# A change to a kernel

A Trainium2 kernel in raw Bass. Each change is traced through the code before it is run; then its result is given, and at the end why.

## The inputs

From the reference program:

~~~python
kernel_name = 'mk_xattn_seq_d1_seqx_r4_8824ba'
_drawn_inputs = setup_inputs
def setup_inputs(seed: int=0):
    np.random.seed(seed)
    _w = jnp.asarray
    def _rec_inputs():
        import jax
        import jax.numpy as jnp
        _rk = jax.random.key(seed)
        x = -0.000719 + 1.001 * jax.random.normal(jax.random.fold_in(_rk, 1), (8, 512, 320), jnp.float32)
        _lenS = 512 - jax.random.randint(jax.random.fold_in(_rk, 7), (8,), 0, max(1, 512 // 4) + 1, jnp.int32)
        _lenS2 = 64 - jax.random.randint(jax.random.fold_in(_rk, 8), (8,), 0, max(1, 64 // 4) + 1, jnp.int32)
        _ctx_2048P = jax.random.normal(jax.random.fold_in(_rk, 11), (8, 16, 512), jnp.float32)
        _ctx_2048c = jax.random.dirichlet(jax.random.fold_in(_rk, 511), 0.3 * jnp.ones((16,), jnp.float32), (8, 64))
        _ctx_2048t = jnp.einsum('bsk,bkd->bsd', _ctx_2048c, _ctx_2048P)
        _ctx_2048t = _ctx_2048t * jax.lax.rsqrt(jnp.mean(jnp.square(_ctx_2048t)) + 1e-12) * 0.953939
        ctx_2048 = 0.00257118 + 0.99863 * (_ctx_2048t + 0.3 * jax.random.normal(jax.random.fold_in(_rk, 611), (8, 64, 512), jnp.float32))
        fside_S_0 = jax.random.uniform(jax.random.fold_in(_rk, 12), (512,), jnp.float32, 0.0, 0.999706)
        return (x, ctx_2048, fside_S_0)
    x, ctx_2048, fside_S_0 = _rec_inputs()
    def _L0_xattn_setup():
        import jax, jax.numpy as jnp
        import numpy as np
        HEADS = 20
        NUM_TOKENS = 4
        IP_SCALE = 1.0
        SEM_SCALE = 0.5
        RESCALE = 1.0
        EPS = 1e-12
        def _l2norm(x, axis=-1):
            n = jnp.sqrt(jnp.sum(x * x, axis=axis, keepdims=True))
            return x / jnp.maximum(n, EPS)
        key = jax.random.key(seed)
        ks = jax.random.split(key, 10)
        B, S, C = (2, 256, 320)
        T, E = (81, 512)
        inp = {'hidden_states': jax.random.normal(ks[0], (B, S, C), jnp.float32), 'encoder_hidden_states': jax.random.normal(ks[1], (B, T, E), jnp.float32), 'spatial_mask': jax.random.uniform(ks[2], (S,), jnp.float32), 'W_q': jax.random.normal(ks[3], (C, C), jnp.float32) * C ** (-0.5), 'W_k': jax.random.normal(ks[4], (E, C), jnp.float32) * E ** (-0.5), 'W_v': jax.random.normal(ks[5], (E, C), jnp.float32) * E ** (-0.5), 'W_k_ip': jax.random.normal(ks[6], (E, C), jnp.float32) * E ** (-0.5), 'W_v_ip': jax.random.normal(ks[7], (E, C), jnp.float32) * E ** (-0.5), 'W_out': jax.random.normal(ks[8], (C, C), jnp.float32) * C ** (-0.5), 'b_out': jnp.zeros((C,), jnp.float32)}
        return inp
    _L0_xattn_all = _L0_xattn_setup()
    _L0_xattn_in = {k: v for k, v in _L0_xattn_all.items() if k in ('W_q', 'W_k', 'W_v', 'W_k_ip', 'W_v_ip', 'W_out', 'b_out')}
    del _L0_xattn_all
    return {'x': x, 'ctx_2048': ctx_2048, 'fside_S_0': fside_S_0, 'L0_xattn_W_q': _L0_xattn_in['W_q'], 'L0_xattn_W_k': _L0_xattn_in['W_k'], 'L0_xattn_W_v': _L0_xattn_in['W_v'], 'L0_xattn_W_k_ip': _L0_xattn_in['W_k_ip'], 'L0_xattn_W_v_ip': _L0_xattn_in['W_v_ip'], 'L0_xattn_W_out': _L0_xattn_in['W_out'], 'L0_xattn_b_out': _L0_xattn_in['b_out']}
def setup_inputs(seed=0):
    import zlib
    import numpy as np
    out = dict(_drawn_inputs(seed))
    spreads = {'L0_xattn_b_out': (0.0, 0.1)}
    factors = {}
    for name, (base, spread) in spreads.items():
        noise = np.random.default_rng([zlib.crc32(name.encode()), seed]).standard_normal(out[name].shape)
        drawn = base * np.exp(spread * noise) if base else spread * noise
        out[name] = jnp.asarray(drawn.astype(out[name].dtype))
    for name, factor in factors.items():
        out[name] = (out[name] * factor).astype(out[name].dtype)
    return out
~~~

## The kernel

This version passes the check below. Parts that the changes do not touch are left out, as marked.

~~~python
import math
from contextlib import ExitStack
import concourse.bass as bass
from concourse import mybir
F32 = mybir.dt.float32
F32R = mybir.dt.float32r
ALU = mybir.AluOpType
ACT = mybir.ActivationFunctionType
AX_X = mybir.AxisListType.X
P = 128
HEADS = 20
NIP = 4
SEM_SCALE = 0.5
EPS = 1e-12
GROUP = 4
DMA = 16
class Batch:
    def __init__(self, number=None, step=None, place=0):
        self.number, self.step, self.place = number, step, place
        self.parity = (number if step is None else 1 + place) % 2
    def count(self, per_batch, extra):
        if self.step is None:
            return self.number * per_batch + extra
        return self.step * (2 * per_batch) + ((1 + self.place) * per_batch + extra)
    def has(self, per_batch, extra, end):
        return self.step is not None or 0 <= self.number * per_batch + extra < end
    def slot(self, per_batch, extra, ring):
        if self.step is None:
            return (self.number * per_batch + extra) % ring, (self.number * per_batch + extra) // ring
        at = (1 + self.place) * per_batch + extra
        return at % ring, self.step * (2 * per_batch // ring) + at // ring
def xattn_kernel(nc, x, ctx_tokens, ip_mask, w_q, w_k, w_v, w_k_ip, w_v_ip, w_out, b_out, out):
    B, S, C = x.shape
    _, TOK, E = ctx_tokens.shape
    T = TOK - NIP
    D = C // HEADS
    SCALE = D ** -0.5
    TILES = S // P
    HALVES = TILES // 2
    HALF = 2 * P
    GROUPS = HEADS // GROUP
    UNITS = TILES * GROUPS
    GROWS = GROUP * D
    EC = E // P
    QC = -(-C // P)
    QROWS = [min(P, C - P * m) for m in range(QC)]
    PAIRS = B // 2
    TABW = TOK + D + 1
    FINW = NIP + D + 1
    ALL_UNITS, ALL_TILES, ALL_HALVES = B * UNITS, B * TILES, B * HALVES
    XRING, YRING, SRING = 4, TILES, TILES
    ERING, TRING = 5, 4
    SLEAD, LEAD, TLEAD = 4, 3, 2
    HPC = P // D
    IPROWS = HEADS * NIP
    KM_STEPS, GV_STEPS = GROUPS, 6
    assert TOK * 2 == P and C == 2 * P + 64 and GROWS * 2 == P and B == 8 and TILES == 4
    es = ExitStack()
    with es:
        def sb(name, shape, dt=F32):
            return es.enter_context(nc.sbuf_tensor(name, shape, dt))
        def pb(name, shape):
            return es.enter_context(nc.psum_tensor(name, shape, F32))
        def sem(name):
            return es.enter_context(nc.semaphore(name))
        place_ctx = sb("place_ctx", [P, PAIRS * E])
        place_w = sb("place_w", [P, 4 * EC * C])
        place_ctxT = sb("place_ctxT", [P, 2 * EC * B * TOK])
        place_used = {}
        def again(place, *shape):
            start = place_used.get(place.name, 0)
            place_used[place.name] = start + math.prod(shape)
            names = "abc"[:len(shape)]
            return place[:, start:start + math.prod(shape)].rearrange(
                f"p ({' '.join(names)}) -> p {' '.join(names)}", **dict(zip(names, shape)))
        ctx_nat = place_ctx[:].rearrange("p (q e) -> p q e", q=PAIRS)
        ip_nat = sb("ip_nat", [B * NIP, E])
        wk, wv, wkip, wvip = (
            place_w[:, EC * C * n:EC * C * (n + 1)].rearrange("p (c n) -> p c n", c=EC) for n in range(4))
# ... lines 80 to 90 left out
        neg_half = sb("neg_half", [P, HEADS])
        ctxT, ctxM = (
            place_ctxT[:, EC * B * TOK * n:EC * B * TOK * (n + 1)].rearrange("p (c t) -> p c t", c=EC) for n in range(2))
        ipn = sb("ipn", [B * NIP, E])
        ip_sq = sb("ip_sq", [B * NIP, E])
        ip_ss = sb("ip_ss", [B * NIP, 1])
        ip_ssc = sb("ip_ssc", [B * NIP, 1])
        ip_rn = sb("ip_rn", [B * NIP, 1])
        ktok = sb("ktok", [P, 2, GROUPS, B * TOK], F32R)
        g_sb = sb("g_sb", [P, PAIRS, TOK])
        v_sb = again(place_ctx, PAIRS, C)
        vip_bd = again(place_ctx, QC, B * HPC * NIP)
        u_sb = again(place_w, 5, C)
        u_nat = again(place_ctxT, B, C)
        u_all = sb("u_all", [IPROWS, B, 2, C], F32R)
        km = sb("km", [P, 2, GROUPS, 2, GROUP * TOK], F32R)
        tab = sb("tab", [P, 2, HEADS, TABW])
        xh = sb("xh", [P, QC, HALF], F32R)
        xl = sb("xl", [P, QC - 1, HALF], F32R)
        qs = sb("qs", [P, 2, GROUPS, HALF], F32R)
        negmax = sb("negmax", [P, ERING, GROUP])
        e_sb = sb("e_sb", [P, ERING, GROUP * TOK])
        eT = again(place_w, TRING, 2 * P)
        junk = again(place_ctxT, 2, GROUP, TOK)
        quad = sb("quad", [P, 2, HEADS])
        sip = sb("sip", [P, SRING, HEADS, NIP])
        fin = again(place_ctxT, 2, HEADS, FINW)
        guard = sb("guard", [P, 2, HEADS])
        quadc = sb("quadc", [P, 2, HEADS])
# ... lines 120 to 139 left out
        BANKS = [sc_ps[:, 0, :], sc_ps[:, 1, :], et_ps[:, 0, :], et_ps[:, 1, :], gv_ps[:, 0, :], gv_ps[:, 1, :]]
        in_ctx, in_wk, in_wq, in_wv = [sem(f"in_ctx{q}") for q in range(PAIRS)], sem("in_wk"), sem("in_wq"), sem("in_wv")
        in_wkip, in_wvip, in_wo, in_ip = sem("in_wkip"), sem("in_wvip"), sem("in_wo"), sem("in_ip")
        in_bias, in_mask = sem("in_bias"), sem("in_mask")
        in_x = [sem(f"in_x{n}") for n in range(XRING)]
        y_stored = [sem(f"y_stored{n}") for n in range(YRING)]
        consts_step, ident_made, consts_made, zeros_made = (
            sem("consts_step"), sem("ident_made"), sem("consts_made"), sem("zeros_made"))
        pre_ctxT, pre_k, pre_v, pre_ipn, pre_g, pre_vip, pre_u = (
            sem(f"pre_{n}") for n in ("ctxT", "k", "v", "ipn", "g", "vip", "u"))
        ctxT_act, ctxT_dve, ctxM_text, ctxM_made = (
            sem("ctxT_act"), sem("ctxT_dve"), sem("ctxM_text"), sem("ctxM_made"))
        ip_step, ip_rn_made, ipn_made = sem("ip_step"), sem("ip_rn_made"), sem("ipn_made")
        k_hi, k_lo, v_copied, g_copied, vip_made = (
            sem("k_hi"), sem("k_lo"), sem("v_copied"), sem("g_copied"), sem("vip_made"))
        wo_hi_made, wo_lo_made, u_lo_made = sem("wo_hi_made"), sem("wo_lo_made"), sem("u_lo_made")
        u_hi_made = sem("u_hi_made")
        u_copied, u_placed, wq_hi_made, wq_lo_made = (
            sem("u_copied"), sem("u_placed"), sem("wq_hi_made"), sem("wq_lo_made"))
        xT_done, xT_hi, xT_lo = sem("xT_done"), sem("xT_hi"), sem("xT_lo")
        q_done, q_hi, q_lo = sem("q_done"), sem("q_hi"), sem("q_lo")
        xb_made = sem("xb_made")
        pool_turn = sem("pool_turn")
        km_made, tab_made = sem("km_made"), sem("tab_made")
        scores_done, max_done, exp_done = sem("scores_done"), sem("max_done"), sem("exp_done")
        eT_done, eT_copied = sem("eT_done"), sem("eT_copied")
        gv_done, quad_done, fin_copied = sem("gv_done"), sem("quad_done"), sem("fin_copied")
        guard_made, quadc_made, rsum_made = sem("guard_made"), sem("quadc_made"), sem("rsum_made")
        lnq_made = sem("lnq_made")
        rnorm_made, semn_made, fused_made = sem("rnorm_made"), sem("semn_made"), sem("fused_made")
        attn_made, ipmax_made, ipd_made, ipe_made = (
            sem("attn_made"), sem("ipmax_made"), sem("ipd_made"), sem("ipe_made"))
        ipsum_made, iprec_made, ipw_made, pip_made = (
            sem("ipsum_made"), sem("iprec_made"), sem("ipw_made"), sem("pip_made"))
        attnT_done, attnT_hi, attnT_lo, out_done, y_made = (
            sem("attnT_done"), sem("attnT_hi"), sem("attnT_lo"), sem("out_done"), sem("y_made"))
        last_done, last_hi, last_lo = sem("last_done"), sem("last_hi"), sem("last_lo")
        LAST_ATTN, LAST_IP, LAST_OUT = BANKS[0], BANKS[1][:, 0:P], BANKS[2][:, 0:C]
# ... lines 178 to 180 left out
        def x_half(half):
            return x.rearrange("b (h t p) c -> (b h) p t c", p=P, t=2)[half]
        MISC_SLOTS = {0: ("x", 0), 1: ("o", 1), 2: ("x", 1), 3: ("q", 0), 4: ("at", 0),
                      5: ("q", 1), 6: ("o", 0), 8: ("q", 2), 9: ("at", 1)}
        MISC_ORDER = list(MISC_SLOTS.values())
        TASK_TILE = {("o", 1): -3, ("at", 0): -2, ("o", 0): -2, ("at", 1): -1}
        FIRST_BANK = {("x", 0): 0, ("x", 1): 1, ("q", 0): 0, ("q", 1): 1, ("q", 2): 0}
        def misc_bank(batch, half, kind, n):
            if batch.number == 0 and half == -1:
                return FIRST_BANK[kind, n]
            return (9 * half + MISC_ORDER.index((kind, n))) % 2
# ... lines 192 to 209 left out
        def misc_task(batch, at):
            h, hu = divmod(at, UNITS // HALVES)
            kind, n = MISC_SLOTS.get(hu, ("", 0))
            if kind in ("x", "q") and batch.has(HALVES, h + 1, ALL_HALVES):
                return kind, n, h, None
            if batch.number == B and 2 * h + TASK_TILE.get((kind, n), 0) == -1:
                return "", 0, 0, None
            if kind in ("at", "o") and batch.has(TILES, 2 * h + TASK_TILE[kind, n], ALL_TILES):
                return kind, n, h, 2 * h + TASK_TILE[kind, n]
            return "", 0, 0, None
        K_BANKS, U_BANKS = (5, 4, 3), (3, 4, 5, 3, 4)
        U_SLOT = 9
        LOOP_STEPS = (B - 2) // 2
        def run_batches(eng, first, body, last):
            first(Batch(0))
            with eng.Fori(0, LOOP_STEPS) as step:
                for place in range(2):
                    body(Batch(step=step, place=place))
            body(Batch(B - 1))
            last(Batch(B))
        block = es.enter_context(nc.Block())
        @block.sync
        def _(sp):
# ... lines 233 to 236 left out
            sp.dma_start(x_nat[:, 0], x_half(0)).then_inc(in_x[0], DMA)
            sp.dma_start(wv, w_v.rearrange("(c p) n -> p c n", p=P)).then_inc(in_wv, DMA)
            sp.dma_start(wk, w_k.rearrange("(c p) n -> p c n", p=P)).then_inc(in_wk, DMA)
            sp.dma_start(wkip, w_k_ip.rearrange("(c p) n -> p c n", p=P)).then_inc(in_wkip, DMA)
            def load_square(nat, w, loaded):
                sp.dma_start(nat[:, 0:QC - 1], w[0:2 * P, :].rearrange("(c p) n -> p c n", p=P)).then_inc(loaded, DMA)
                for row in (0, 64):
                    sp.dma_start(nat[row:row + 64, QC - 1], w[2 * P:C, :]).then_inc(loaded, DMA)
# ... lines 245 to 252 left out
            for b in range(B):
                for m in range(2):
                    r, blk = 32 * (b % 4), 2 * m + b // 4
                    sp.dma_start(u_nat[32 * m:32 * m + 32, b], u_sb[r:r + 32, blk]).then_inc(u_placed, DMA)
                sp.dma_start(u_nat[64:80, b], u_sb[16 * b:16 * b + 16, 4]).then_inc(u_placed, DMA)
            def store(batch, s):
                sp.wait_ge(y_made, batch.count(TILES, s + 1))
                sp.dma_start(out_t[batch.count(TILES, s)], y_sb[:, s]).then_inc(y_stored[s], DMA)
            def stores_and_loads(batch, number):
                for h in range(HALVES):
                    store(batch, 2 * h)
                    store(batch, 2 * h + 1)
                    if number is None or number < B - 2:
                        slot, _ = batch.slot(HALVES, h, XRING)
                        sp.dma_start(x_nat[:, slot], x_half(batch.count(HALVES, h + XRING))).then_inc(in_x[slot], DMA)
# ... lines 268 to 276 left out
        def _(pool):
# ... lines 278 to 305 left out
            def km_step(batch, c):
                cols = batch.count(TOK, 0)
                g.tensor_tensor(
                    km[:, batch.parity, c].rearrange("p s (j t) -> p s j t", t=TOK),
                    ktok[:, :, c, bass.ds(cols, TOK)].unsqueeze(2).to_broadcast([P, 2, GROUP, TOK]),
                    group_mask[:].unsqueeze(1).unsqueeze(3).to_broadcast([P, 2, GROUP, TOK]),
                    ALU.mult).then_inc(km_made, 1)
            def tab_step(batch, n):
# ... lines 314 to 317 left out
                if n < 4:
                    h0 = 10 * (n // 2) + r
                    g.tensor_copy(tab[rows, batch.parity, h0:h0 + 9:2, 0:TOK],
                                  g_sb[src:src + T, pair, :].unsqueeze(1).to_broadcast([T, 5, TOK])
                                  if isinstance(pair, int) else
                                  g_sb[src:src + T, bass.ds(pair, 1), :].to_broadcast([T, 5, TOK])).then_inc(tab_made, 1)
                else:
                    v = v_sb[src:src + T, bass.ds(pair, 1), :].rearrange("p a (h d) -> p (a h) d", d=D)
# ... lines 326 to 328 left out
            def add_bias(batch, half):
                slot, _ = batch.slot(HALVES, half, XRING)
                pool.wait_ge(xT_done, batch.count(2 * HALVES, 2 * half + 2))
                g.tensor_tensor(x_nat[:, slot], x_nat[:, slot],
                                bias_all[:].unsqueeze(1).to_broadcast([P, 2, C]), ALU.add).then_inc(xb_made, 1)
            pool.wait_ge(zeros_made, 6)
            pool.wait_ge(g_copied, 2)
            for n in range(GV_STEPS):
                if n == 4:
                    pool.wait_ge(v_copied, 1)
                tab_step(Batch(0), n)
            for c in range(GROUPS):
                pool.wait_ge(k_hi, 2 * c + 2)
                pool.wait_ge(k_lo, 2 * c + 2)
                km_step(Batch(0), c)
            pool.wait_ge(in_bias, DMA)
            pool.wait_ge(in_mask, DMA)
            add_bias(Batch(0), 0)
            def nxt(batch):
                return (Batch(batch.number + 1) if batch.step is None else
                        Batch(step=batch.step, place=batch.place + 1))
            def builds(batch, s, part):
                if not batch.has(1, 1, B):
                    return
                to = nxt(batch)
                k = 2 * s + part
                if k == 0 and batch.has(1, -1, B):
                    pool.wait_ge(scores_done, batch.count(UNITS, 0))
                    pool.wait_ge(gv_done, batch.count(UNITS, 0))
                for c in ((0,), (1,), (2,), (3,), (4,), (), (), ())[k]:
                    km_step(to, c)
                if k == 5 and batch.number == 0:
                    pool.wait_ge(v_copied, PAIRS)
                if k in (5, 7):
                    pool.wait_ge(fused_made, batch.count(TILES, s))
                    pool.sem_inc(pool_turn, 1)
                for n in ((), (), (), (), (), (0, 1), (2, 3), (4, 5))[k]:
                    tab_step(to, n)
            def tile(batch, s):
                builds(batch, s, 0)
                if batch.has(TILES, s - 1, ALL_TILES):
                    n, par = batch.count(TILES, s), (s - 1) % 2
                    pool.wait_ge(rsum_made, n)
                    g.tensor_tensor(attn[:, par].rearrange("p (h d) -> p h d", d=D), fin[:, par, :, NIP:NIP + D],
                                    rsum[:, par].unsqueeze(2).to_broadcast([P, HEADS, D]), ALU.mult).then_inc(attn_made, 1)
# ... lines 374 to 390 left out
            def body(batch):
                for s in range(TILES):
                    tile(batch, s)
            def drain(batch):
                for s in range(2):
                    tile(batch, s)
            run_batches(pool, body, body, drain)
        @block.scalar
        def _(act):
            nc.scalar.preload_act_table_set("natural_log_exp_and_others")
            def x_hi(batch, half, n):
                act.wait_ge(xT_done, batch.count(2 * HALVES, 2 * half + n + 1))
                ps = mi_ps[:, misc_bank(batch, half - 1, "x", n), :]
                if n == 0:
                    nc.scalar.copy(xh[:, 0:2, :], ps.rearrange("p (c t) -> p c t", c=2)).then_inc(xT_hi, 1)
                else:
                    nc.scalar.copy(xh[0:64, 2, :], ps[64:P, 0:HALF]).then_inc(xT_hi, 1)
            def q_high(batch, half, m):
                act.wait_ge(q_done, batch.count(3 * HALVES, 3 * half + m + 1))
                ps = mi_ps[:, misc_bank(batch, half - 1, "q", m), :]
                for a in range(QROWS[m] // 64):
                    last = nc.scalar.copy(qs[0:64, half % 2, 2 * m + a, :], ps[64 * a:64 * a + 64, 0:HALF])
                last.then_inc(q_hi, 1)
            def exps(batch, u):
                slot, bank = u % ERING, u % 2
                act.wait_ge(max_done, batch.count(UNITS, u + 1))
                for j in range(GROUP):
                    last = nc.scalar.activation(e_sb[:, slot, TOK * j:TOK * j + T], sc_ps[:, bank, TOK * j:TOK * j + T],
                                                ACT.Exp, bias=negmax[:, slot, j:j + 1])
                last.then_inc(exp_done, 1)
            def copy_fin(batch, u):
                s, c = divmod(u, GROUPS)
                act.wait_ge(quad_done, batch.count(UNITS, u + 1))
                ps = gv_ps[:, u % 2, 0:GROUP * TABW].rearrange("p (h w) -> p h w", w=TABW)
                nc.scalar.copy(fin[:, s % 2, GROUP * c:GROUP * c + GROUP, :], ps[:, :, TOK - NIP:TABW]).then_inc(fin_copied, 1)
            def copy_eT(batch, u):
                act.wait_ge(eT_done, batch.count(UNITS, u + 1))
                nc.scalar.copy(eT[:, u % TRING, :], et_ps[:, u % 2, 0:2 * P]).then_inc(eT_copied, 1)
            for q in range(PAIRS):
                if q % 2 == 0:
                    act.wait_ge(pre_ctxT, q + 1)
                    nc.scalar.copy(ctxT[:, :, P * q:P * q + P],
                                   BANKS[q].rearrange("p (c t) -> p c t", c=EC)).then_inc(ctxT_act, 1)
                else:
                    act.wait_ge(ctxT_dve, q // 2 + 1)
                nc.scalar.copy(ctxM[:, :, P * q:P * q + P].rearrange("p c (b t) -> p c b t", t=TOK)[:, :, :, 0:T],
                               BANKS[q].rearrange("p (c b t) -> p c b t", b=2, t=TOK)[:, :, :, 0:T]).then_inc(ctxM_text, 1)
            x_hi(Batch(0), 0, 0)
            x_hi(Batch(0), 0, 1)
            act.wait_ge(in_wq, 3 * DMA)
            nc.scalar.copy(wq_hi[:], wq_nat[:]).then_inc(wq_hi_made, 1)
            act.wait_ge(in_wo, 3 * DMA)
            nc.scalar.copy(wo_parts[:, 0], wo[:]).then_inc(wo_hi_made, 1)
            for q in range(PAIRS - 1):
                act.wait_ge(pre_v, q + 1)
                nc.scalar.copy(v_sb[:, q, :], BANKS[q][:, 0:C]).then_inc(v_copied, 1)
            for m in range(QC):
                act.wait_ge(pre_k, m + 1)
                for a in range(QROWS[m] // 64):
                    for half in range(2):
                        nc.scalar.activation(ktok[64 * half:64 * half + 64, 0, 2 * m + a, :],
                                             BANKS[K_BANKS[m]][64 * a:64 * a + 64, :], ACT.Copy, scale=SCALE).then_inc(k_hi, 1)
# ... lines 453 to 456 left out
            exps(Batch(0), 1)
            act.wait_ge(pre_v, PAIRS)
            nc.scalar.copy(v_sb[:, PAIRS - 1, :], mi_ps[:, 1, 0:C]).then_inc(v_copied, 1)
            copy_eT(Batch(0), 0)
            for n in range(5):
                act.wait_ge(pre_u, n + 1)
                nc.scalar.copy(u_sb[:, n], BANKS[U_BANKS[n]][:, 0:C]).then_inc(u_copied, 1)
            exps(Batch(0), 2)
            copy_eT(Batch(0), 1)
            def slot(batch, u):
# ... lines 467 to 474 left out
                    q_high(batch, h + 1, m)
                if kind == "at":
                    act.wait_ge(attnT_done, batch.count(TILES, t + 1))
                    ps = mi_ps[:, misc_bank(batch, h, "at", m), :]
                    nc.scalar.copy(attnT[:, 0:2 * P], ps[:, 0:2 * P])
                    nc.scalar.copy(attnT[0:64, 2 * P:3 * P], ps[0:64, 2 * P:3 * P])
                    nc.scalar.copy(attnT[0:IPROWS, 3 * P:4 * P], ps[0:IPROWS, 3 * P:4 * P]).then_inc(attnT_hi, 1)
                if batch.has(UNITS, u + LEAD, ALL_UNITS):
                    exps(batch, u + LEAD)
                if batch.number == 0 and 0 <= u - U_SLOT < B:
                    if u == U_SLOT:
                        act.wait_ge(u_placed, 3 * B * DMA)
                    nc.scalar.copy(u_all[:, u - U_SLOT, 0], u_nat[0:IPROWS, u - U_SLOT]).then_inc(u_hi_made, 1)
                if j == 3 and before:
                    act.wait_ge(quadc_made, n)
                    nc.scalar.activation(lnq[:, par], quadc[:, par], ACT.Ln).then_inc(lnq_made, 1)
                if batch.has(UNITS, u + TLEAD, ALL_UNITS):
                    copy_eT(batch, u + TLEAD)
                if j == 3 and before:
                    act.wait_ge(lnq_made, n)
                    nc.scalar.activation(rnorm[:, par], lnq[:, par], ACT.Exp, scale=-0.5).then_inc(rnorm_made, 1)
                if j == 0 and batch.has(TILES, s - 2, ALL_TILES):
                    act.wait_ge(ipd_made, batch.count(TILES, s - 1))
                    nc.scalar.activation(ipe[:, s % 2], ipd[:, s % 2], ACT.Exp).then_inc(ipe_made, 1)
            def body(batch):
                for u in range(UNITS):
                    slot(batch, u)
            def drain(batch):
                for u in range(GROUPS + 1):
                    slot(batch, u)
                act.wait_ge(last_done, 1)
                nc.scalar.copy(last_attnT[:, 0:2 * P], LAST_ATTN[:, 0:2 * P])
                nc.scalar.copy(last_attnT[0:64, 2 * P:3 * P], LAST_ATTN[0:64, 2 * P:3 * P]).then_inc(last_hi, 1)
                act.wait_ge(last_done, 2)
                nc.scalar.copy(last_attnT[0:IPROWS, 3 * P:4 * P], LAST_IP[0:IPROWS]).then_inc(last_hi, 1)
            run_batches(act, body, body, drain)
        @block.vector
        def _(dve):
# ... lines 513 to 516 left out
            def x_low(batch, half, n):
                dve.wait_ge(xT_hi, batch.count(2 * HALVES, 2 * half + n + 1))
                ps = mi_ps[:, misc_bank(batch, half - 1, "x", n), :]
                if n == 0:
                    v.tensor_tensor(xl[:], ps.rearrange("p (c t) -> p c t", c=2), xh[:, 0:2, :].bitcast(F32),
                                    ALU.subtract).then_inc(xT_lo, 1)
                else:
                    v.tensor_tensor(xh[64:P, 2, :], ps[64:P, 0:HALF], xh[0:64, 2, :].bitcast(F32),
                                    ALU.subtract).then_inc(xT_lo, 1)
            def q_low(batch, half, m):
                dve.wait_ge(q_hi, batch.count(3 * HALVES, 3 * half + m + 1))
                ps = mi_ps[:, misc_bank(batch, half - 1, "q", m), :]
                for a in range(QROWS[m] // 64):
                    c = 2 * m + a
                    last = v.tensor_tensor(qs[64:P, half % 2, c, :], ps[64 * a:64 * a + 64, 0:HALF],
                                           qs[0:64, half % 2, c, :].bitcast(F32), ALU.subtract)
                last.then_inc(q_lo, 1)
            def maxima(batch, u):
                s, c = divmod(u % UNITS, GROUPS)
                dve.wait_ge(scores_done, batch.count(UNITS, u + 1))
                ps = sc_ps[:, u % 2, 0:GROUP * TOK].rearrange("p (h t) -> p h t", t=TOK)
                v.tensor_copy(sip[:, s % SRING, GROUP * c:GROUP * c + GROUP, :], ps[:, :, T:TOK])
                v.tensor_reduce(negmax[:, u % ERING, :], ps[:, :, 0:T], AX_X, ALU.max, negate=True).then_inc(max_done, 1)
            def quadratic(batch, u):
                s, c = divmod(u, GROUPS)
                dve.wait_ge(gv_done, batch.count(UNITS, u + 1))
                for j in range(GROUP):
                    h = GROUP * c + j
                    last = v.tensor_tensor_reduce(
                        out=junk[:, u % 2, j, 0:T], in0=gv_ps[:, u % 2, TABW * j:TABW * j + T],
                        in1=e_sb[:, u % ERING, TOK * j:TOK * j + T], scale=1.0, scalar=0.0,
                        op0=ALU.mult, op1=ALU.add, accum_out=quad[:, s % 2, h:h + 1])
                last.then_inc(quad_done, 1)
            dve.wait_ge(in_ip, DMA)
            v.tensor_tensor_reduce(out=ip_sq[:], in0=ip_nat[:], in1=ip_nat[:], scale=1.0, scalar=0.0,
                                   op0=ALU.mult, op1=ALU.add, accum_out=ip_ss[:]).then_inc(ip_step, 1)
            dve.wait_ge(ip_step, 1)
            v.tensor_scalar(ip_ssc[:], ip_ss[:], EPS * EPS, None, ALU.max).then_inc(ip_step, 1)
            for q in (1, 3):
                dve.wait_ge(pre_ctxT, q + 1)
                v.tensor_copy(ctxT[:, :, P * q:P * q + P], BANKS[q].rearrange("p (c t) -> p c t", c=EC)).then_inc(ctxT_dve, 1)
                if q == 1:
                    dve.wait_ge(ip_rn_made, 1)
                    v.tensor_scalar(ipn[:], ip_nat[:], ip_rn[:], SEM_SCALE, ALU.mult, ALU.mult).then_inc(ipn_made, 1)
            dve.wait_ge(pre_ipn, 1)
            v.tensor_copy(ctxM.rearrange("p c (b t) -> p (c b) t", t=TOK)[:, :, T:TOK],
                          BANKS[5][:, 0:EC * B * NIP].rearrange("p (c n) -> p c n", n=NIP)).then_inc(ctxM_made, 1)
            x_low(Batch(0), 0, 0)
            x_low(Batch(0), 0, 1)
            dve.wait_ge(wq_hi_made, 1)
            v.tensor_tensor(wq_lo[:], wq_nat[:], wq_hi[:].bitcast(F32), ALU.subtract).then_inc(wq_lo_made, 1)
            dve.wait_ge(pre_g, 1)
            for r in range(2):
                v.tensor_copy(g_sb[64 * r:64 * r + 64],
                              BANKS[4][64 * r:64 * r + 64, :].rearrange("p (q t) -> p q t", q=PAIRS)[:, :, 64 * r:64 * r + 64]
                              ).then_inc(g_copied, 1)
            dve.wait_ge(wo_hi_made, 1)
            v.tensor_tensor(wo_parts[:, 1], wo[:], wo_parts[:, 0].bitcast(F32), ALU.subtract).then_inc(wo_lo_made, 1)
            for m in range(QC):
                for a in range(QROWS[m] // 64):
                    for half in range(2):
                        c = 2 * m + a
                        dve.wait_ge(k_hi, 2 * c + 2)
                        v.scalar_tensor_tensor(out=ktok[64 * half:64 * half + 64, 1, c, :],
                                               in0=BANKS[K_BANKS[m]][64 * a:64 * a + 64, :], scalar=SCALE,
                                               in1=ktok[64 * half:64 * half + 64, 0, c, :].bitcast(F32),
                                               op0=ALU.mult, op1=ALU.subtract).then_inc(k_lo, 1)
                if m == 1:
                    q_low(Batch(0), 0, 0)
# ... lines 586 to 588 left out
            q_low(Batch(0), 0, 2)
            dve.wait_ge(pre_vip, 1)
            for m in range(QC):
                hp = QROWS[m] // D
# ... lines 593 to 599 left out
            maxima(Batch(0), 2)
            def attnT_lows(batch, bank, t):
                dve.wait_ge(attnT_hi, batch.count(TILES, t + 1))
                ps = mi_ps[:, bank, :]
                v.tensor_tensor(attnT_low[:, 0:2 * P], ps[:, 0:2 * P], attnT[:, 0:2 * P].bitcast(F32), ALU.subtract)
                v.tensor_tensor(attnT[64:P, 2 * P:3 * P], ps[0:64, 2 * P:3 * P], attnT[0:64, 2 * P:3 * P].bitcast(F32),
                                ALU.subtract)
                v.tensor_tensor(attnT_low[0:IPROWS, 2 * P:3 * P], ps[0:IPROWS, 3 * P:4 * P],
                                attnT[0:IPROWS, 3 * P:4 * P].bitcast(F32), ALU.subtract).then_inc(attnT_lo, 1)
            def add_residual(batch, bank, t):
                slot, _ = batch.slot(HALVES, t // 2, XRING)
                dve.wait_ge(out_done, batch.count(TILES, t + 1))
                dve.wait_ge(xb_made, batch.count(HALVES, t // 2 + 1))
                if batch.has(TILES, t - YRING, ALL_TILES):
                    dve.wait_ge(y_stored[t % YRING], batch.count(DMA, DMA * (t // TILES + 1)))
                product = LAST_OUT if bank is None else mi_ps[:, bank, 0:C]
                v.tensor_tensor(y_sb[:, t % YRING], product, x_nat[:, slot, t % 2], ALU.add).then_inc(y_made, 1)
            def slot(batch, u):
# ... lines 618 to 623 left out
                if j == 0 and before2:
                    dve.wait_ge(ipmax_made, n2)
                    v.tensor_tensor(ipd[:, par2], fused[:, par2], ipmax[:, par2].unsqueeze(2).to_broadcast([P, HEADS, NIP]),
                                    ALU.subtract).then_inc(ipd_made, 1)
                if j == 1 and before2:
                    dve.wait_ge(ipe_made, n2)
                    v.tensor_reduce(ipsum[:, par2], ipe[:, par2], AX_X, ALU.add).then_inc(ipsum_made, 1)
                if j == 2 and before2:
                    dve.wait_ge(ipsum_made, n2)
                    v.reciprocal(iprec[:, par2], ipsum[:, par2]).then_inc(iprec_made, 1)
                if j == 2 and before:
                    dve.wait_ge(fin_copied, batch.count(UNITS, GROUPS * s))
                    ssum = fin[:, par, :, FINW - 1]
                    v.reciprocal(rsum[:, par], ssum).then_inc(rsum_made, 1)
# ... lines 638 to 645 left out
                if batch.has(UNITS, u - 1, ALL_UNITS):
                    quadratic(batch, u - 1)
                if j == 2 and before:
                    dve.wait_ge(guard_made, n)
                    v.tensor_tensor(quadc[:, par], quad[:, par], guard[:, par], ALU.max).then_inc(quadc_made, 1)
                if j == 4 and before:
                    dve.wait_ge(fused_made, n)
                    v.tensor_reduce(ipmax[:, par], fused[:, par], AX_X, ALU.max).then_inc(ipmax_made, 1)
                kind, m, h, t = misc_task(batch, u - 1)
                if kind == "x" and m == 0:
                    x_low(batch, h + 1, m)
                if kind == "q":
                    q_low(batch, h + 1, m)
                if batch.number == 0 and 0 <= u - U_SLOT < B:
                    k = u - U_SLOT
                    dve.wait_ge(u_hi_made, k + 1)
                    v.tensor_tensor(u_all[:, k, 1], u_nat[0:IPROWS, k], u_all[:, k, 0].bitcast(F32),
                                    ALU.subtract).then_inc(u_lo_made, 1)
                if kind == "at":
                    attnT_lows(batch, misc_bank(batch, h, "at", m), t)
            def body(batch):
                for u in range(UNITS):
                    slot(batch, u)
            def drain(batch):
                for u in range(2 * GROUPS - 2):
                    slot(batch, u)
                dve.wait_ge(last_hi, 1)
                v.tensor_tensor(last_attnT_low[:, 0:2 * P], LAST_ATTN[:, 0:2 * P], last_attnT[:, 0:2 * P].bitcast(F32), ALU.subtract)
                v.tensor_tensor(last_attnT[64:P, 2 * P:3 * P], LAST_ATTN[0:64, 2 * P:3 * P], last_attnT[0:64, 2 * P:3 * P].bitcast(F32),
                                ALU.subtract).then_inc(last_lo, 1)
                slot(batch, 2 * GROUPS - 2)
                dve.wait_ge(last_hi, 2)
                v.tensor_tensor(last_attnT_low[0:IPROWS, 2 * P:3 * P], LAST_IP[0:IPROWS],
                                last_attnT[0:IPROWS, 3 * P:4 * P].bitcast(F32), ALU.subtract).then_inc(last_lo, 1)
                add_residual(batch, None, -1)
            run_batches(dve, body, body, drain)
        @block.tensor
        def _(pe):
# ... lines 684 to 728 left out
            def e_transposes(batch, u):
                pe.wait_ge(exp_done, batch.count(UNITS, u + 1))
                if batch.has(UNITS, u - 2, ALL_UNITS):
                    pe.wait_ge(eT_copied, batch.count(UNITS, u - 1))
                for r in range(2):
                    last = tr(et_ps[:, u % 2, P * r:P * r + P], e_sb[:, u % ERING, P * r:P * r + P], ident[:])
                last.then_inc(eT_done, 1)
            def table_products(batch, u):
                s, c = divmod(u, GROUPS)
                pe.wait_ge(eT_copied, batch.count(UNITS, u + 1))
                if batch.has(UNITS, u - 2, ALL_UNITS):
                    pe.wait_ge(fin_copied, batch.count(UNITS, u - 1))
                if u == 0:
                    pe.wait_ge(tab_made, batch.count(GV_STEPS, GV_STEPS))
                for r in range(2):
                    h = GROUP * c + 2 * r
                    last = mm(gv_ps[:, u % 2, 2 * TABW * r:2 * TABW * r + 2 * TABW], eT[:, u % TRING, P * r:P * r + P],
                              tab[:, batch.parity, h:h + 2, :].rearrange("p h w -> p (h w)"), start=True, stop=True)
                last.then_inc(gv_done, 1)
            def attn_transposes(batch, h, n, t):
                par = t % 2
                pe.wait_ge(attn_made, batch.count(TILES, t + 1))
                pe.wait_ge(pip_made, batch.count(TILES, t + 1))
                before = bank_released(batch, h, "at", n)
                if before:
                    pe.wait_ge(*before)
                ps = mi_ps[:, misc_bank(batch, h, "at", n), :]
                for c in range(QC):
                    tr(ps[0:QROWS[c], P * c:P * c + P], attn[:, par, P * c:P * c + QROWS[c]], ident[:])
                tr(ps[0:IPROWS, 3 * P:4 * P], pip[:, par].rearrange("p h n -> p (h n)"), ident[:]).then_inc(attnT_done, 1)
            def out_project(batch, h, n, t, part):
                ps = mi_ps[:, misc_bank(batch, h, "o", n), 0:C]
                if part == 0:
                    pe.wait_ge(attnT_lo, batch.count(TILES, t + 1))
                    before = bank_released(batch, h, "o", n)
                    if before:
                        pe.wait_ge(*before)
                steps = out_steps(batch, t, attnT, attnT_low)
                for n in (range(6) if part == 0 else range(6, len(steps))):
                    last = mm(ps, steps[n][0], steps[n][1], start=n == 0, stop=n == len(steps) - 1)
                if part == 1:
                    last.then_inc(out_done, 1)
            def out_steps(batch, t, high, low):
                steps = [(high[:, P * c:P * c + P], wo_parts[:, n, c, :]) for c in range(3) for n in range(2)]
                steps += [(low[:, P * c:P * c + P], wo_parts[:, 0, c, :]) for c in range(2)]
                ip_hi, ip_lo = high[0:IPROWS, 3 * P:4 * P], low[0:IPROWS, 2 * P:3 * P]
                b = batch.count(1, t // TILES)
                u_row = (lambda n: u_all[:, b, n, :]) if isinstance(b, int) else (
                    lambda n: u_all[:, bass.ds(b, 1), n, :].rearrange("p b c -> p (b c)"))
                steps += [(ip_hi, u_row(0)), (ip_hi, u_row(1)), (ip_lo, u_row(0))]
                return steps
            def last_attn_transposes():
                par = (TILES - 1) % 2
                pe.wait_ge(attn_made, B * TILES)
                for c in range(QC):
                    last = tr(LAST_ATTN[0:QROWS[c], P * c:P * c + P], attn[:, par, P * c:P * c + QROWS[c]], ident[:])
                last.then_inc(last_done, 1)
            def last_products(batch):
                n, par = B * TILES, (TILES - 1) % 2
                steps = out_steps(batch, -1, last_attnT, last_attnT_low)
                pe.wait_ge(last_lo, 1)
                for k in range(len(steps) - 3):
                    mm(LAST_OUT, steps[k][0], steps[k][1], start=k == 0, stop=False)
                pe.wait_ge(pip_made, n)
                tr(LAST_IP[0:IPROWS], pip[:, par].rearrange("p h n -> p (h n)"), ident[:]).then_inc(last_done, 1)
                pe.wait_ge(last_lo, 2)
                for k in range(len(steps) - 3, len(steps)):
                    last = mm(LAST_OUT, steps[k][0], steps[k][1], start=False, stop=k == len(steps) - 1)
                last.then_inc(out_done, 1)
            pe.wait_ge(ident_made, 1)
            for q in range(PAIRS):
                pe.wait_ge(in_ctx[q], DMA)
                for c in range(EC):
                    last = tr(BANKS[q][:, P * c:P * c + P], ctx_nat[:, q, P * c:P * c + P], ident[:])
                last.then_inc(pre_ctxT, 1)
            pe.wait_ge(ipn_made, 1)
            for c in range(EC):
                last = tr(BANKS[5][:, 32 * c:32 * c + 32], ipn[:, P * c:P * c + P], ident[0:B * NIP, 0:B * NIP])
            last.then_inc(pre_ipn, 1)
            x_transposes(Batch(0), 0, 0)
            x_transposes(Batch(0), 0, 1)
            pe.wait_ge(ctxM_made, 1)
            for q in range(PAIRS):
                pe.wait_ge(ctxM_text, q + 1)
                for c in range(EC):
                    last = mm(BANKS[4][:, P * q:P * q + P], ctxT[:, c, P * q:P * q + P], ctxM[:, c, P * q:P * q + P],
                              start=c == 0, stop=c == EC - 1)
            last.then_inc(pre_g, 1)
            pe.wait_ge(in_wv, DMA)
            def v_product(q, bank):
                for c in range(EC):
                    last = mm(bank[:, 0:C], ctxT[:, c, P * q:P * q + P], wv[:, c, :], start=c == 0, stop=c == EC - 1)
                last.then_inc(pre_v, 1)
            for q in range(PAIRS - 1):
                v_product(q, BANKS[q])
            by_batch = ctxT.rearrange("p c (b t) -> p c b t", t=TOK)
            pe.wait_ge(in_wk, DMA)
            pe.wait_ge(in_wkip, DMA)
            for m in range(QC):
                if m == 1:
                    pe.wait_ge(g_copied, 2)
                if m == 2:
                    pe.wait_ge(v_copied, PAIRS - 1)
                ps = BANKS[K_BANKS[m]][0:QROWS[m], :].rearrange("p (b t) -> p b t", t=TOK)
                for c in range(EC):
                    mm(ps[:, :, 0:T], wk[:, c, P * m:P * m + QROWS[m]], by_batch[:, c, :, 0:T], start=c == 0, stop=c == EC - 1)
                for c in range(EC):
                    last = mm(ps[:, :, T:TOK], wkip[:, c, P * m:P * m + QROWS[m]], by_batch[:, c, :, T:TOK],
                              start=c == 0, stop=c == EC - 1)
                last.then_inc(pre_k, 1)
                if m == 0:
                    pe.wait_ge(wq_lo_made, 1)
                q_project(Batch(0), 0, m)
            scores(Batch(0), 0)
            scores(Batch(0), 1)
            pe.wait_ge(in_wvip, DMA)
            pe.wait_ge(k_lo, 4)
            for m in range(QC):
                for c in range(EC):
                    last = mm(BANKS[5][0:QROWS[m], 32 * m:32 * m + 32].rearrange("p (b n) -> p b n", n=NIP),
                              wvip[:, c, P * m:P * m + QROWS[m]], by_batch[:, c, :, T:TOK], start=c == 0, stop=c == EC - 1)
            last.then_inc(pre_vip, 1)
            pe.wait_ge(q_lo, 2)
# ... lines 852 to 893 left out
            def body(batch):
                for u in range(UNITS):
                    slot(batch, u)
            def drain(batch):
                for u in range(2 * GROUPS - 2):
                    if u == GROUPS + 1:
                        last_attn_transposes()
                    slot(batch, u)
                last_products(batch)
            run_batches(pe, body, body, drain)
_INS = ["x", "ctx_2048", "fside_S_0", "L0_xattn_W_q", "L0_xattn_W_k", "L0_xattn_W_v",
        "L0_xattn_W_k_ip", "L0_xattn_W_v_ip", "L0_xattn_W_out", "L0_xattn_b_out"]
def kernel(**inputs):
# ... lines 907 to 911 left out
    for name in _INS:
        a = _np.ascontiguousarray(inputs[name])
        arrays[f"in_{name}"] = a
        args.append(nc.dram_tensor(f"in_{name}", a.shape, mybir.dt.from_np(a.dtype), kind="ExternalInput").ap())
    out = nc.dram_tensor("out", inputs["x"].shape, F32, kind="ExternalOutput").ap()
# ... lines 917 to 921 left out
~~~

## The check

Each version is built for the chip and then run in the instruction-level simulator with its race detector on. The run must end, and the outputs must be finite and agree with the reference within bounds. A version can fail by a data race, a semaphore race, a deadlock, NaN or inf, wrong values, a read of memory that it has not written, or a refusal by the build. The simulator fills memory that was never written with NaN and refuses most reads of bytes that still belong to an earlier tile.

## Change 1, to the kernel above

~~~diff
--- before.py
+++ after.py
@@ -102,8 +102,13 @@
         vip_bd = again(place_ctx, QC, B * HPC * NIP)
         u_sb = again(place_w, 5, C)
         u_nat = again(place_ctxT, B, C)
-        u_all = sb("u_all", [IPROWS, B, 2, C], F32R)
+        u_all = sb("u_all", [P, B, 2, C], F32R)
+        wv_hi, wv_lo, wk_hi, wk_lo = (
+            u_all[:].rearrange("p b s c -> p (b s c)")[:, EC * C * n:EC * C * (n + 1)].rearrange("p (c n) -> p c n", c=EC)
+            for n in range(4))
         km = sb("km", [P, 2, GROUPS, 2, GROUP * TOK], F32R)
+        ctx_hi = km[:, 1].rearrange("p g s t -> p (g s t)")[:, 0:EC * B * TOK].rearrange("p (c t) -> p c t", c=EC)
+        ctx_lo = sb("ctx_lo", [P, EC, B * TOK], F32R)
         tab = sb("tab", [P, 2, HEADS, TABW])
         xh = sb("xh", [P, QC, HALF], F32R)
         xl = sb("xl", [P, QC - 1, HALF], F32R)
@@ -154,6 +159,8 @@
             sem("k_hi"), sem("k_lo"), sem("v_copied"), sem("g_copied"), sem("vip_made"))
         wo_hi_made, wo_lo_made, u_lo_made = sem("wo_hi_made"), sem("wo_lo_made"), sem("u_lo_made")
         u_hi_made = sem("u_hi_made")
+        ctx_hi_made, ctx_lo_made = sem("ctx_hi_made"), sem("ctx_lo_made")
+        wv_hi_made, wv_lo_made, wk_hi_made, wk_lo_made = sem("wv_hi_made"), sem("wv_lo_made"), sem("wk_hi_made"), sem("wk_lo_made")
         u_copied, u_placed, wq_hi_made, wq_lo_made = (
             sem("u_copied"), sem("u_placed"), sem("wq_hi_made"), sem("wq_lo_made"))
         xT_done, xT_hi, xT_lo = sem("xT_done"), sem("xT_hi"), sem("xT_lo")
@@ -352,13 +359,13 @@
                     return
                 to = nxt(batch)
                 k = 2 * s + part
+                if k == 0 and batch.number == 0:
+                    pool.wait_ge(v_copied, PAIRS)
                 if k == 0 and batch.has(1, -1, B):
                     pool.wait_ge(scores_done, batch.count(UNITS, 0))
                     pool.wait_ge(gv_done, batch.count(UNITS, 0))
                 for c in ((0,), (1,), (2,), (3,), (4,), (), (), ())[k]:
                     km_step(to, c)
-                if k == 5 and batch.number == 0:
-                    pool.wait_ge(v_copied, PAIRS)
                 if k in (5, 7):
                     pool.wait_ge(fused_made, batch.count(TILES, s))
                     pool.sem_inc(pool_turn, 1)
@@ -437,6 +444,13 @@
                                BANKS[q].rearrange("p (c b t) -> p c b t", b=2, t=TOK)[:, :, :, 0:T]).then_inc(ctxM_text, 1)
             x_hi(Batch(0), 0, 0)
             x_hi(Batch(0), 0, 1)
+            act.wait_ge(ctxT_act, 2)
+            act.wait_ge(ctxT_dve, 2)
+            nc.scalar.copy(ctx_hi, ctxT).then_inc(ctx_hi_made, 1)
+            act.wait_ge(in_wv, DMA)
+            nc.scalar.copy(wv_hi, wv).then_inc(wv_hi_made, 1)
+            act.wait_ge(in_wk, DMA)
+            nc.scalar.copy(wk_hi, wk).then_inc(wk_hi_made, 1)
             act.wait_ge(in_wq, 3 * DMA)
             nc.scalar.copy(wq_hi[:], wq_nat[:]).then_inc(wq_hi_made, 1)
             act.wait_ge(in_wo, 3 * DMA)
@@ -484,7 +498,7 @@
                 if batch.number == 0 and 0 <= u - U_SLOT < B:
                     if u == U_SLOT:
                         act.wait_ge(u_placed, 3 * B * DMA)
-                    nc.scalar.copy(u_all[:, u - U_SLOT, 0], u_nat[0:IPROWS, u - U_SLOT]).then_inc(u_hi_made, 1)
+                    nc.scalar.copy(u_all[0:IPROWS, u - U_SLOT, 0], u_nat[0:IPROWS, u - U_SLOT]).then_inc(u_hi_made, 1)
                 if j == 3 and before:
                     act.wait_ge(quadc_made, n)
                     nc.scalar.activation(lnq[:, par], quadc[:, par], ACT.Ln).then_inc(lnq_made, 1)
@@ -563,6 +577,12 @@
                           BANKS[5][:, 0:EC * B * NIP].rearrange("p (c n) -> p c n", n=NIP)).then_inc(ctxM_made, 1)
             x_low(Batch(0), 0, 0)
             x_low(Batch(0), 0, 1)
+            dve.wait_ge(ctx_hi_made, 1)
+            v.tensor_tensor(ctx_lo[:], ctxT, ctx_hi.bitcast(F32), ALU.subtract).then_inc(ctx_lo_made, 1)
+            dve.wait_ge(wv_hi_made, 1)
+            v.tensor_tensor(wv_lo, wv, wv_hi.bitcast(F32), ALU.subtract).then_inc(wv_lo_made, 1)
+            dve.wait_ge(wk_hi_made, 1)
+            v.tensor_tensor(wk_lo, wk, wk_hi.bitcast(F32), ALU.subtract).then_inc(wk_lo_made, 1)
             dve.wait_ge(wq_hi_made, 1)
             v.tensor_tensor(wq_lo[:], wq_nat[:], wq_hi[:].bitcast(F32), ALU.subtract).then_inc(wq_lo_made, 1)
             dve.wait_ge(pre_g, 1)
@@ -659,7 +679,7 @@
                 if batch.number == 0 and 0 <= u - U_SLOT < B:
                     k = u - U_SLOT
                     dve.wait_ge(u_hi_made, k + 1)
-                    v.tensor_tensor(u_all[:, k, 1], u_nat[0:IPROWS, k], u_all[:, k, 0].bitcast(F32),
+                    v.tensor_tensor(u_all[0:IPROWS, k, 1], u_nat[0:IPROWS, k], u_all[0:IPROWS, k, 0].bitcast(F32),
                                     ALU.subtract).then_inc(u_lo_made, 1)
                 if kind == "at":
                     attnT_lows(batch, misc_bank(batch, h, "at", m), t)
@@ -773,8 +793,8 @@
                 steps += [(low[:, P * c:P * c + P], wo_parts[:, 0, c, :]) for c in range(2)]
                 ip_hi, ip_lo = high[0:IPROWS, 3 * P:4 * P], low[0:IPROWS, 2 * P:3 * P]
                 b = batch.count(1, t // TILES)
-                u_row = (lambda n: u_all[:, b, n, :]) if isinstance(b, int) else (
-                    lambda n: u_all[:, bass.ds(b, 1), n, :].rearrange("p b c -> p (b c)"))
+                u_row = (lambda n: u_all[0:IPROWS, b, n, :]) if isinstance(b, int) else (
+                    lambda n: u_all[0:IPROWS, bass.ds(b, 1), n, :].rearrange("p b c -> p (b c)"))
                 steps += [(ip_hi, u_row(0)), (ip_hi, u_row(1)), (ip_lo, u_row(0))]
                 return steps
             def last_attn_transposes():
@@ -814,24 +834,35 @@
                     last = mm(BANKS[4][:, P * q:P * q + P], ctxT[:, c, P * q:P * q + P], ctxM[:, c, P * q:P * q + P],
                               start=c == 0, stop=c == EC - 1)
             last.then_inc(pre_g, 1)
-            pe.wait_ge(in_wv, DMA)
+            pe.wait_ge(wv_hi_made, 1)
             def v_product(q, bank):
-                for c in range(EC):
-                    last = mm(bank[:, 0:C], ctxT[:, c, P * q:P * q + P], wv[:, c, :], start=c == 0, stop=c == EC - 1)
+                tokens = slice(P * q, P * q + P)
+                steps = [(cc[:, c, tokens], ww[:, c, :]) for cc, ww in ((ctx_hi, wv_hi), (ctx_lo, wv_hi), (ctx_hi, wv_lo))
+                         for c in range(EC)]
+                for n, (cc, ww) in enumerate(steps):
+                    if q == 0 and n == EC:
+                        pe.wait_ge(ctx_lo_made, 1)
+                    if q == 0 and n == 2 * EC:
+                        pe.wait_ge(wv_lo_made, 1)
+                    last = mm(bank[:, 0:C], cc, ww, start=n == 0, stop=n == len(steps) - 1)
                 last.then_inc(pre_v, 1)
             for q in range(PAIRS - 1):
                 v_product(q, BANKS[q])
             by_batch = ctxT.rearrange("p c (b t) -> p c b t", t=TOK)
-            pe.wait_ge(in_wk, DMA)
+            pe.wait_ge(wk_lo_made, 1)
             pe.wait_ge(in_wkip, DMA)
+            text_hi, text_lo = (cc.rearrange("p c (b t) -> p c b t", t=TOK)[:, :, :, 0:T] for cc in (ctx_hi, ctx_lo[:]))
             for m in range(QC):
                 if m == 1:
                     pe.wait_ge(g_copied, 2)
                 if m == 2:
                     pe.wait_ge(v_copied, PAIRS - 1)
                 ps = BANKS[K_BANKS[m]][0:QROWS[m], :].rearrange("p (b t) -> p b t", t=TOK)
-                for c in range(EC):
-                    mm(ps[:, :, 0:T], wk[:, c, P * m:P * m + QROWS[m]], by_batch[:, c, :, 0:T], start=c == 0, stop=c == EC - 1)
+                cols = slice(P * m, P * m + QROWS[m])
+                steps = [(ww[:, c, cols], cc[:, c]) for ww, cc in ((wk_hi, text_hi), (wk_lo, text_hi), (wk_hi, text_lo))
+                         for c in range(EC)]
+                for n, (ww, cc) in enumerate(steps):
+                    mm(ps[:, :, 0:T], ww, cc, start=n == 0, stop=n == len(steps) - 1)
                 for c in range(EC):
                     last = mm(ps[:, :, T:TOK], wkip[:, c, P * m:P * m + QROWS[m]], by_batch[:, c, :, T:TOK],
                               start=c == 0, stop=c == EC - 1)
~~~

### Trace

1. Hunks, in order.
 - Buffers: `u_all` goes from 80 to 128 partitions; `wv_hi, wv_lo, wk_hi, wk_lo` are views of it; `ctx_hi` is a view of `km[:, 1]`; `ctx_lo` is new.
 - Semaphores: six added, for the ctx, wv and wk highs and lows.
 - Pool: the `v_copied` wait moves from k == 5 to k == 0.
 - ACT: three copies after `x_hi`. DVE: three subtractions after `x_low`.
 - `u_all` accesses in ACT, DVE and PE become `[0:IPROWS, ...]`.
 - PE: the V products and the text part of the K products become three-term F32R sums of 12 matmuls; the `in_wv` and `in_wk` waits leave PE.

2. Do the views fit? `u_all` holds 8·2·320 = 5120 elements per partition. Each weight view takes EC·C = 4·320 = 1280, so n = 3 ends at 5120, exactly the end. `km[:, 1]` holds 5·2·256 = 2560, and `ctx_hi` takes 4·512 = 2048. All views stay in bounds, and each has its owner's F32R dtype.

3. Space. `u_all` keeps 20480 bytes per partition, because unused partitions are reserved anyway. `ctx_lo` adds 2048·4 = 8192 bytes.
 - Large printed items: `place_ctx` 8192, `place_w` 20480, `place_ctxT` 16384, three ip buffers 6144, `ktok` 20480, `g_sb` 1024, `u_all` 20480, `km` 20480, `tab` 12960, `xh` 3072, `xl` 2048, `qs` 10240, `e_sb` 5120, `sip` 1280, `negmax` 80: together 148464.
 - The rest (x, wq, wo, y, attention buffers) is declared on left-out lines. The total with `ctx_lo` stands against about 208 KiB = 212992 by the Trainium skill's SBUF page.
 - The declarations are unseen, so no total can be formed. A space refusal stays a residual risk, not a finding.

4. Who writes `ctxT` before ACT copies it? ACT writes q = 0 and 2, giving `ctxT_act` = 2; DVE writes q = 1 and 3, giving `ctxT_dve` = 2. ACT waits for both before `nc.scalar.copy(ctx_hi, ctxT)`, so its own read-after-write is covered too. DVE reads `ctxT` and `ctx_hi` after `ctx_hi_made`, which follows those waits. The read is fully ordered.

5. Weight loads. ACT waits `in_wv` and `in_wk` at 16 before copying. DVE reads `wv` and `wk` only after `wv_hi_made` and `wk_hi_made`, which carry the DMA order on. PE no longer reads the raw `wv` and `wk`, so losing its DMA waits leaves no bare read. `in_wkip` is still waited on for `wkip`.

6. PE reads, by hand. At q = 0, n = 0..3 need `ctx_hi` and `wv_hi`: `wv_hi_made` is on a later ACT copy than `ctx_hi`, and ACT is a strict FIFO. At n = 4 comes `ctx_lo_made`, at n = 8 `wv_lo_made`. For q = 1 and 2 the counts already hold. K waits `wk_lo_made`, which follows `wk_hi_made`. Each term has its writer before its first read.

7. Operands and accumulation. V: stationary [128, 128], moving [128, 320], output 320 fp32 columns. K: stationary 128 or 64 columns, moving [128, 8, 60] = 480 columns. Both operands are F32R and both outputs fit one bank. `start` is at n = 0 and `stop` at n = 11. In K the `wkip` group starts only after the text group has finished; its `start` clears the bits of the bank but no data, so the text sums survive. The split gives hi·hi + lo·hi + hi·lo, dropping only lo·lo.

8. Can `km_step(Batch(1), 0)` overwrite `ctx_hi` under a reader? Pool's first trip has k = 0, number 0, parity 1: it writes `km[:, 1, 0]`, elements 0..511 of the region. It now first meets `pool.wait_ge(v_copied, PAIRS)`.
 - The fourth `v_copied` is ACT's copy after `act.wait_ge(pre_v, PAIRS)`. ACT also passed all `pre_k` waits before it, so all K and V products have completed.
 - DVE's read for `ctx_lo` precedes `ctx_lo_made`, which PE waited for. With the wait left at k = 5 this write would have been bare; the move closes it.

9. Does the moved wait deadlock? Pool has already made batch 0's tables, its `km` and `add_bias(Batch(0), 0)`. ACT reaches the fourth copy after `exps(Batch(0), 1)`, which needs scores from parity 0 and DVE's maxima; neither needs Pool's k = 0 build. The `v_product` call for q = 3 and ACT lines 453 to 456 are left out; the printed order shows no cycle. `pool_turn` increments stay at k = 5 and 7.

10. When does `u_all` take its real contents? ACT's first write is at u = 9, after `u_placed` reaches 3·8·16 = 384. Those DMAs follow `u_copied`, whose ACT copies come after `pre_k` and all four `pre_v`. PE's reads of all four weight views are done, and DVE's low writes were waited for by PE. DVE writes `u_all[0:IPROWS, k, 1]` after `u_hi_made` = k + 1. Middle trip u = 12 has k = 3, elements 1920..2559; last u = 16 has k = 7, ending at 5119. No stale weights are read, since `u_row` is limited to 80 rows.

11. Reuse of the raw weights and `ctxT`. `u_sb` covers elements 0..1599 of `place_w`, over `wk` and part of `wv`; `eT` covers 1600..2623. ACT and DVE now read `wk` and `wv`. ACT's writes come after `pre_v` = 4 and follow `wk_lo_made` and `wv_lo_made` through PE. `u_nat` covers 0..2559 of `place_ctxT`; its DMAs come after the u products and so after DVE's `ctxT` read. `junk` and `fin` lie above 2560 and meet no new reader.

12. Prologue cycle? ACT's three copies need only DMA and the earlier ctxT work. DVE's three subtractions need ACT only. PE finishes `pre_g` before it waits for `wv_hi_made`; DVE copies `g_sb` after `pre_g`, and PE asks for `g_copied` only at m == 1. `wq_lo` comes after `wk_lo` on DVE, needs `wq_hi`, and PE asks for it after K m = 0. The waits run one way.

13. Semaphores: each new one has a single increment and waits for 1. No mixed increments can meet a wait.

14. Forecast: no race, stale read or cycle follows from the printed lines. The riskiest new access is `ctx_hi` inside `km[:, 1]`, closed by `pool.wait_ge(v_copied, PAIRS)` at k == 0. The remaining doubt is the 8192 added bytes. The version is expected to pass.

Verdict before the run: it passes the check (chance of passing: 80 in 100).

### Result

The version passed the check.

## Why change 1 passed

A near version failed with a data race:

~~~text
RaceCondition: Single-core race (core 0)
READ(place_ctxT) without proper synchronization with prior op WRITE(place_ctxT) which is Activation instruction #1, but this READ is only synchronized with Activation instructions through #0.
Prior Instruction I-758 : ACT TensorCopy wait:S[pre_ctxT]>=1 out=[dt.float32@place_ctxT_set:[[4096, 128], [512, 4], [1, 128]]] in=[dt.float32@sc_ps_set:[[1024, 128], [1, 512]]]  update:S[ctxT_act]++1
Current Instruction I-771 : ACT TensorCopy out=[dt.float32r@km_set+2560:[[5120, 128], [1, 2048]]] in=[dt.float32@place_ctxT_set:[[4096, 128], [1, 2048]]]  update:S[ctx_hi_made]++1
~~~

From that version to this one:

~~~diff
--- before.py
+++ after.py
@@ -445,4 +445,6 @@
             x_hi(Batch(0), 0, 0)
             x_hi(Batch(0), 0, 1)
+            act.wait_ge(ctxT_act, 2)
+            act.wait_ge(ctxT_dve, 2)
             nc.scalar.copy(ctx_hi, ctxT).then_inc(ctx_hi_made, 1)
             act.wait_ge(in_wv, DMA)
@@ -833,5 +835,5 @@
                               start=c == 0, stop=c == EC - 1)
             last.then_inc(pre_g, 1)
-            pe.wait_ge(ctx_lo_made, 1)
+            pe.wait_ge(wv_hi_made, 1)
             def v_product(q, bank):
                 tokens = slice(P * q, P * q + P)
@@ -839,4 +841,6 @@
                          for c in range(EC)]
                 for n, (cc, ww) in enumerate(steps):
+                    if q == 0 and n == EC:
+                        pe.wait_ge(ctx_lo_made, 1)
                     if q == 0 and n == 2 * EC:
                         pe.wait_ge(wv_lo_made, 1)
~~~

The place likeliest to break was the new ACT copy `nc.scalar.copy(ctx_hi, ctxT)`. It reads all 2048 columns of `ctxT`, which two engines write: ACT for q = 0 and 2 (`ctxT_act`), DVE for q = 1 and 3 (`ctxT_dve`). `act.wait_ge(ctxT_act, 2)` and `act.wait_ge(ctxT_dve, 2)` stand directly before it.

The near version lacks both lines. Its message names the pair: I-758, the ACT copy that waits `S[pre_ctxT]>=1` and updates `ctxT_act`, and I-771, the ACT copy into `km_set+2560`, which is `km[:, 1]`. Both run on ACT, yet the message counts the read as synchronized only through Activation #0. The earlier ACT wait `act.wait_ge(ctxT_dve, q // 2 + 1)` covers DVE's halves, but nothing covered ACT's own.

The rule is the message's: queue order on one engine does not synchronize a read with an earlier write. The Trainium skill's PSUM page says only that ScalarE's queue is strict FIFO; its VectorE page measures stale same-engine reads, including a ScalarE accumulator output used as the next op's `scale`. A plain ACT copy of a much older tile is not measured there.

The other large risk, `km_step` overwriting `ctx_hi`, is closed by `pool.wait_ge(v_copied, PAIRS)` at k == 0; its absence is not run.

On a chip. No chip run of this version is shown, and a pass in the simulator leaves that open.

The trace in hindsight. Step 4 decided it: it found both writers and the ACT self-wait. Step 6 holds: PE waits for `wv_hi_made`, which fires when a later ACT copy completes, and with ACT's strict FIFO that covers `ctx_hi` at n = 0..3; the message rejects only an ACT read that waits for no semaphore of the earlier ACT write. The pass shows the checker accepts `wv_hi_made` as covering the earlier ACT copy. Step 10 speaks of `u_all` writes after `u_placed` = 384; 3·8·16 = 384 agrees. Step 3 rested on left-out declarations; the pass settles that the build has space. Step 9 rested on left-out lines for the q = 3 product; the pass settles the deadlock doubt.

To carry over. When a new instruction reads a buffer whose parts several engines wrote, check that each writer is covered, by a semaphore wait (its own, or one carried on through another engine's increment) or an explicit drain, the reading engine's own earlier writes included.
